# A change to a kernel

A Trainium2 kernel in raw Bass. Each change is traced through the code before it is run; then its result is given, and at the end why.

## The inputs

The reference program's inputs, by name, type and shape:

~~~text
x: float32 [100000, 64]
src: int32 [50000]
dst: int32 [50000]
edge_attr_16: float32 [50000, 16]
L0_gnn_W_l: float32 [64, 64]
L0_gnn_b_l: float32 [64]
L0_gnn_W_r: float32 [64, 64]
L0_gnn_b_r: float32 [64]
L0_gnn_W_e: float32 [16, 64]
L0_gnn_att: float32 [4, 16]
L0_gnn_bias: float32 [64]
L0_gnn_gamma: float32 [64]
L0_gnn_beta: float32 [64]
L1_gnn_W: float32 [64, 64]
L1_gnn_b: float32 [64]
~~~

## The kernel

This version passes the check below. Parts that the changes do not touch are left out, as marked.

~~~python
from contextlib import ExitStack
import concourse.bass as bass
from concourse import mybir
F32 = mybir.dt.float32
I32 = mybir.dt.int32
U32 = mybir.dt.uint32
ALU = mybir.AluOpType
ACT = mybir.ActivationFunctionType
AX_X = mybir.AxisListType.X
P = 128
N = 100000
E = 50000
D = 64
ED = 16
H = 4
C = D // H
TILES = 49
BLOCKS = -(-E // (P * TILES))
EP = BLOCKS * P * TILES
GROUP = 7
GROUPS = TILES // GROUP
ALLT = BLOCKS * TILES
CNT = D
DEN = D + 1
REC = D + 1 + H
ROW = D + 1
ROWS = 24
DVE_ROWS = 4
CHUNK = P * ROWS
CHUNKS = -(-N // CHUNK)
ZROWS = -(-N // (P * BLOCKS * GROUPS))
NT = P * ZROWS * BLOCKS * GROUPS
BIG = 1.0e30
SKIP = float(1 << 20)
LN_EPS = 1e-5
BN_EPS = 1e-5
SLOPE = 0.2
RSQRT_MAGIC = float(0x5F3759DF)
def build(nc, x, src, dst, ea, W_l, b_l, W_r, b_r, W_e, att, bias, gamma, beta, W2, b2, agg, x1t, out):
    ctx = ExitStack()
    with ctx:
        def sb(name, shape, dt=F32):
            return ctx.enter_context(nc.sbuf_tensor(name, shape, dt))
        def psum(name, shape):
            return ctx.enter_context(nc.psum_tensor(name, shape, F32))
        def sem(name):
            return ctx.enter_context(nc.semaphore(name))
        waits_passed = sem("waits_passed")
        def wait_alone(eng, signal, count):
            eng.wait_ge(signal, count)
            eng.sem_inc(waits_passed, 1)
# ... lines 52 to 63 left out
        ones = sb("ones", [1, P])
        eps = sb("eps", [P, 1])
        w_h = sb("w_h", [P, 2 * D])
        w_ea = sb("w_ea", [GROUP * ED + 2, GROUP * 2 * D])
        w_2 = sb("w_2", [P, 2 * D])
        block_last = sb("block_last", [1, BLOCKS], I32)
        chunk_first = sb("chunk_first", [1, CHUNKS], I32)
        blocks_f = sb("blocks_f", [1, CHUNKS])
        blocks_needed = sb("blocks_needed", [1, CHUNKS], I32)
        att_b = sb("att_b", [P, D])
        b2_b = sb("b2_b", [P, D])
        bn_b = sb("bn_b", [P, D])
        b_rows = sb("b_rows", [1, 512])
        stat_sum = sb("stat_sum", [1, 2 * D])
        ea_in = [sb(f"ea_in{s}", [P, GROUP * ED + 2]) for s in range(2)]
        ea_t = sb("ea_t", [GROUP * ED + 2, P])
        stats = sb("stats", [P, 2 * GROUP, 6])
        small = [sb(f"small{j}", [P, 7, 2 * GROUP]) for j in range(3)]
        small = [small[g % 2] for g in range(GROUPS - 1)] + [small[2]]
# ... lines 83 to 89 left out
        statd = sb("statd", [P, ROWS, 6])
        nw = [sb(f"nw{s}", [P, 8, ROWS]) for s in range(2)]
        work = sb("work", [P, 8 * ROWS * ROW + 3 * ROWS * D])
        def pieces(sizes, at=0):
            views = []
            for n in sizes:
                views.append(work[:, at:at + n])
                at += n
            return views
        dense = pieces([ROWS * ROW] * 8 + [ROWS * D] * 3)
        xd, ad, od, hd, sT = dense[0:3], dense[3:6], dense[6:8], dense[8:10], dense[10]
        vecs, bn, bn_ab = (sT[0:1, a * D:b * D].rearrange("p (j c) -> p j c", c=D) for a, b in ((0, 3), (3, 11), (11, 13)))
        edge_sizes = [2 * GROUP * D] * (GROUPS + 2) + [GROUP * P, GROUP * D, TILES * D] + [TILES * H] * 5 + \
            [3 * TILES * H, H * (TILES + 1), TILES]
        edge = pieces(edge_sizes)
        zero = work[:, sum(edge_sizes):sum(edge_sizes) + ZROWS * ROW]
        dst_i, prev_i, next_i = (v.bitcast(I32) for v in pieces([ALLT] * 3))
        block_in = work[0:1, 3 * ALLT:3 * ALLT + CHUNKS * BLOCKS].rearrange("p (m k) -> p m k", k=BLOCKS)
        xg = edge[0:GROUPS]
        edge = edge[GROUPS - 3:]
        sq = edge[3].rearrange("p (t c) -> p t c", c=D)
        hn, hT = edge[4], edge[5]
        zs = edge[6].rearrange("p (t c) -> p t c", c=D)
# ... lines 113 to 119 left out
        ps_z = psum("ps_z", [P, 1536])
        ps_e = psum("ps_e", [P, 512])
        ps_c = psum("ps_c", [P, 512])
        ps_o = [ps_t[0:1, 1024:1024 + D], ps_z[0:1, 1024:1024 + D]]
        def t3(ap, c):
            return ap.rearrange("p (t c) -> p t c", c=c)
        def rows_of(ap):
            return t3(ap, ROW)[:, :, 0:D]
        def over_c(ap, n):
            return ap.unsqueeze(len(ap.shape)).to_broadcast(list(ap.shape) + [n])
        def over_r(ap, n):
            return ap.unsqueeze(1).to_broadcast([ap.shape[0], n] + list(ap.shape[1:]))
        edges_in = sem("edges_in")
# ... lines 133 to 137 left out
        with nc.Block() as block:
            @block.sync
            def _(sp):
                def per_edge(ap):
                    return ap.rearrange("(k p t) -> p k t", p=P, t=TILES)
                def tile3(t):
                    return t[:, 0:ALLT].rearrange("p (k t) -> p k t", t=TILES)
                sp.dma_start(tile3(dst_i), per_edge(dst[1:1 + EP])).then_inc(edges_in, 16)
                sp.dma_start(tile3(prev_i), per_edge(dst[0:EP])).then_inc(edges_in, 16)
                sp.dma_start(tile3(next_i), per_edge(dst[2:2 + EP])).then_inc(edges_in, 16)
                sp.dma_start(tile3(src_i), per_edge(src)).then_inc(edges_in, 16)
                every = dst[1:1 + EP].rearrange("(k r) -> k r", r=P * TILES)
                sp.dma_start(block_last[:, :], every[:, P * TILES - 1:P * TILES].rearrange("k o -> o k"),
                             allow_slow_non_contiguous=True).then_inc(edges_in, 16)
            @block.scalar
            def _(act):
                act.wait_ge(cleared, 4)
                act.dma_start(w_h[0:D, 0:D], W_l).then_inc(weights_in, 16)
                act.dma_start(w_h[0:D, D:2 * D], W_l).then_inc(weights_in, 16)
                act.dma_start(w_h[D:2 * D, D:2 * D], W_r).then_inc(weights_in, 16)
                for j in range(GROUP):
                    act.dma_start(w_ea[j * ED:(j + 1) * ED, j * 2 * D + D:(j + 1) * 2 * D], W_e).then_inc(weights_in, 16)
                k0 = GROUP * ED
                for j in range(GROUP):
                    act.dma_start(w_ea[k0:k0 + 1, j * 2 * D:j * 2 * D + D], b_l.unsqueeze(0)).then_inc(weights_in, 16)
                    act.dma_start(w_ea[k0:k0 + 1, j * 2 * D + D:(j + 1) * 2 * D], b_l.unsqueeze(0)).then_inc(weights_in, 16)
                    act.dma_start(w_ea[k0 + 1:k0 + 2, j * 2 * D + D:(j + 1) * 2 * D], b_r.unsqueeze(0)).then_inc(weights_in, 16)
                act.dma_start(w_2[0:D, 0:D], W2).then_inc(weights_in, 16)
                act.dma_start(w_2[D:2 * D, D:2 * D], W2).then_inc(weights_in, 16)
                act.dma_start(att_b[:, :], att.rearrange("h c -> (h c)").partition_broadcast(P)).then_inc(weights_in, 16)
                act.dma_start(b2_b[:, :], b2.partition_broadcast(P)).then_inc(weights_in, 16)
                act.wait_ge(weights_in, 16 * (3 + GROUP + 3 * GROUP + 4))
            @block.gpsimd
            def _(pool):
                pool.memset(ident[:, :], 0.0).then_inc(ident_zero, 1)
                pool.wait_ge(ident_zero, 1)
                pool.affine_select(out=ident[:, :], in_=ident[:, :], compare_op=ALU.not_equal, fill=1.0,
                                   base=0, pattern=[[-1, P]], channel_multiplier=1).then_inc(ident_zero, 1)
                pool.iota(chunk_first[:, :], pattern=[[-CHUNK, CHUNKS]], base=(CHUNKS - 1) * CHUNK,
                          channel_multiplier=0).then_inc(chunks_known, 1)
                pool.wait_ge(chunks_known, 1)
                pool.memset(chunk_first[:, 0:1], N - CHUNK).then_inc(chunks_known, 1)
                pool.wait_ge(ident_zero, 2)
            @block.vector
            def _(dve):
                dve.memset(zero, 0.0).then_inc(cleared, 1)
                dve.memset(w_h[:, :], 0.0).then_inc(cleared, 1)
                dve.memset(w_ea[:, :], 0.0).then_inc(cleared, 1)
                dve.memset(w_2[:, :], 0.0).then_inc(cleared, 1)
                dve.memset(ones[:, :], 1.0)
                dve.memset(eps[:, :], LN_EPS)
                dve.memset(stat_sum[:, :], 0.0)
                dve.memset(run_m[:, :], -BIG)
                dve.memset(run_v[:, :], 0.0)
                for s in range(2):
                    dve.memset(ea_in[s][:, GROUP * ED:GROUP * ED + 2], 1.0)
                dve.memset(src_i[:, ALLT:ALLT + TILES], 0)
                dve.memset(dstg_i[:, ALLT:ALLT + TILES], 0)
                dve.wait_ge(edges_in, 80)
                dve.wait_ge(chunks_known, 2)
                dve.tensor_tensor(same[:, :], dst_i[:, :], prev_i[:, :], ALU.is_equal)
                dve.tensor_tensor(is_end[:, :], dst_i[:, :], next_i[:, :], ALU.not_equal)
                dve.tensor_tensor(block_in, over_r(block_last[:, :], CHUNKS),
                                  over_c(chunk_first[:, :], BLOCKS), ALU.is_ge)
                before = t3(prev_i[:, :], TILES)[:, :, 0]
                dve.tensor_tensor(t3(first[:, :], TILES), t3(dst_i[:, :], TILES), over_c(before, TILES), ALU.is_equal)
                dve.tensor_scalar(dstg_i[:, 0:ALLT], dst_i[:, :], float(N - 1), None, ALU.min)
                dve.drain()
                dve.reduce_sum(blocks_f[:, :], block_in, AX_X)
                dve.tensor_scalar(dis_dst[:, :], is_end[:, :], -SKIP, SKIP, ALU.mult, ALU.add)
                dve.drain()
                dve.tensor_copy(blocks_needed[:, :], blocks_f[:, :])
                dve.tensor_tensor(row_i[:, :], dst_i[:, :], dis_dst[:, :], ALU.add)
                dve.drain()
        def slot_use(k, g):
            return k * (GROUPS - GROUPS // 2) + g // 2 if g % 2 == 0 else k * (GROUPS // 2) + g // 2
        def norm_sums(dve, st, out, n):
            half = D // 2
            dve.tensor_tensor(out[:, 0, 0:n], st[:, 0:n, 1], st[:, 0:n, 4], ALU.add)
            dve.tensor_tensor(out[:, 1, 0:n], st[:, 0:n, 1], st[:, 0:n, 4], ALU.subtract)
            dve.tensor_tensor(out[:, 6, 0:n], st[:, 0:n, 2], st[:, 0:n, 5], ALU.add)
            dve.drain()
            dve.tensor_tensor(out[:, 1, 0:n], out[:, 1, 0:n], out[:, 1, 0:n], ALU.mult)
            dve.drain()
            return dve.scalar_tensor_tensor(out=out[:, 2, 0:n], in0=out[:, 1, 0:n], scalar=half / 2.0,
                                            in1=out[:, 6, 0:n], op0=ALU.mult, op1=ALU.add)
        def scan_over_partitions(dve, row, run, n, op0, op1, ps):
            dve.tensor_copy(row[0:n, :], ps[0:n, 0:2 * P])
            dve.tensor_copy(run[0:n, 0:1], run[0:n, P:P + 1])
            dve.drain()
            return dve.tensor_tensor_scan(run[0:n, 1:P + 1], row[0:n, P:2 * P], row[0:n, 0:P], run[0:n, 0:1], op0, op1)
# ... lines 229 to 250 left out
        sum_rows_t = sem("sum_rows_t")
        sum_run = sem("sum_run")
        sum_carry = sem("sum_carry")
        o_ready = sem("o_ready")
        o_squared = sem("o_squared")
        stats_psum = sem("stats_psum")
        def over_groups(eng, group, finish_block, before):
            def one_block(k, last):
                for g in range(1, GROUPS):
                    group(k, g)
                before(k, last)
                if not last:
                    group(k + 1, 0)
                finish_block(k)
            group(0, 0)
            with eng.Fori(0, BLOCKS - 1) as k:
                one_block(k, False)
            one_block(BLOCKS - 1, True)
        with nc.Block() as block:
            @block.sync
            def _(sp):
                ea_r = ea.rearrange("(k p t) c -> k p (t c)", p=P, t=TILES)
                with sp.Fori(0, BLOCKS) as k:
                    for g in range(GROUPS):
                        s, use = g % 2, slot_use(k, g)
                        sp.wait_ge(ea_turned[s], use + 1)
                        sp.dma_start(ea_in[s][:, 0:GROUP * ED],
                                     ea_r[bass.ds(k, 1), :, g * GROUP * ED:(g + 1) * GROUP * ED]
                                     .rearrange("k p c -> p (k c)")).then_inc(ea_landed[s], 16)
                        sp.dma_start(agg[bass.ds((k * GROUPS + g) * (P * ZROWS), P * ZROWS), :]
                                     .rearrange("(p r) c -> p (r c)", p=P), zero).then_inc(agg_zeroed, 16)
                sp.wait_ge(agg_zeroed, 16 * BLOCKS * GROUPS)
            @block.gpsimd
            def _(pool):
                with pool.Fori(0, BLOCKS) as k:
                    for g in range(GROUPS):
                        s = g
                        wait_alone(pool, idx_staged, k * GROUPS + (g + 1))
                        wait_alone(pool, xg_free[g], k + 1)
                        for t in range(GROUP):
                            for side in range(2):
                                a = (2 * t + side) * D
                                i = side * GROUP + t
                                pool.indirect_dma_start(
                                    xg[s][:, a:a + D], None, x,
                                    bass.IndirectOffsetOnAxis(ap=idx_stage[s][:, i:i + 1].bitcast(U32), axis=0),
                                    bounds_check=N - 1, oob_is_err=False).then_inc(gathered[s], 16)
            @block.scalar
            def _(act):
                def normalize(k, g):
                    s, n = g, k * GROUPS + (g + 1)
                    act.wait_ge(var_ready, n)
                    act.activation(small[g][:, 3, :], small[g][:, 2, :], ACT.Sqrt, bias=eps[:, :],
                                   scale=1.0 / D).then_inc(std_ready, 1)
                    act.wait_ge(scale_ready, n)
                    act.wait_ge(hT_psum, n)
# ... lines 307 to 324 left out
                def group(k, g):
                    normalize(k, g)
                    if g:
                        take_z(k, g - 1)
                    take_turned(k, g)
                def finish_block(k):
                    act.wait_ge(expo_in, k + 1)
                    act.activation(expo, expo, ACT.Exp).then_inc(expo_out, 1)
                    wait_alone(act, o_ready, k + 1)
                    act.activation(t3(wide, D), rec[:, bass.ds(k * TILES, TILES), 0:D], ACT.Square).then_inc(o_squared, 1)
                over_groups(act, group, finish_block, lambda k, last: take_z(k, GROUPS - 1))
            @block.tensor
# ... lines 337 to 382 left out
            def _(dve):
                def stage_indices(k, g):
                    a = k * TILES + g * GROUP
                    dve.tensor_copy(idx_stage[g][:, 0:GROUP], src_i[:, bass.ds(a, GROUP)])
                    dve.tensor_copy(idx_stage[g][:, GROUP:2 * GROUP], dstg_i[:, bass.ds(a, GROUP)]).then_inc(idx_staged, 1)
                def layer_norm(k, g):
                    s, n = g, k * GROUPS + (g + 1)
                    dve.wait_ge(gathered[g], (k + 1) * (2 * GROUP * 16))
                    stage_indices(k + 1, g)
                    for r in range(2 * GROUP):
                        dve.bn_stats(stats[:, r, :], xg[s][:, r * D:(r + 1) * D])
                    dve.drain()
                    norm_sums(dve, stats, small[g], 2 * GROUP).then_inc(var_ready, 1)
                    dve.wait_ge(std_ready, n)
                    dve.reciprocal(small[g][:, 4, :], small[g][:, 3, :])
                    dve.drain()
                    dve.scalar_tensor_tensor(out=small[g][:, 5, :], in0=small[g][:, 0, :], scalar=-0.5, in1=small[g][:, 4, :],
                                             op0=ALU.mult, op1=ALU.mult).then_inc(scale_ready, 1)
# ... lines 401 to 415 left out
                dve.sem_inc(z_ready, 1)
                def add_stats(k):
                    dve.wait_ge(stats_psum, k + 1)
                    for j in range(2):
                        part = stat_sum[:, j * D:(j + 1) * D]
                        dve.tensor_tensor(part, part, ps_o[j], ALU.add)
                def group(k, g):
                    if g == 1:
                        layer_norm(k, 1)
                    if 0 < g < GROUPS - 1:
                        layer_norm(k, g + 1)
                    if g:
                        logits(k, g - 1)
                def before_next(k, last):
                    if not last:
                        layer_norm(k + 1, 0)
                    logits(k, GROUPS - 1)
                def finish_block(k):
                    blk = bass.ds(k * TILES, TILES)
                    add_stats(k)
# ... lines 436 to 445 left out
                    dve.wait_ge(max_rows_t, k + 1)
                    scan_over_partitions(dve, row_m, run_m, H, ALU.add, ALU.max, ps_c).then_inc(max_run, 1)
                    dve.wait_ge(max_carry, k + 1)
                    dve.tensor_copy(mx[:, :, 0], ps_e[:, 0:H])
# ... lines 450 to 459 left out
                    dve.drain()
                    dve.tensor_scalar(expo, expo, 0.0, None, ALU.min).then_inc(expo_in, 1)
                    dve.wait_ge(expo_out, k + 1)
                    dve.tensor_tensor(rfac[:, :, :], expo[:, 0, :, :], over_r(same[:, blk], H), ALU.mult)
# ... lines 464 to 500 left out
                    dve.reciprocal(wide_d[:, :, :], wide_d[:, :, :])
                    dve.drain()
                    dve.tensor_tensor(heads, heads, over_c(wide_d[:, :, :], C), ALU.mult).then_inc(o_ready, 1)
                for j in range(2):
                    dve.memset(ps_o[j], 0.0)
                dve.drain()
                layer_norm(0, 0)
                over_groups(dve, group, finish_block, before_next)
                add_stats(BLOCKS)
                dve.drain()
        def chunk_at(ap, w, m):
            start = N - CHUNK if isinstance(m, int) and m == 0 else (CHUNKS - 1 - m) * CHUNK if isinstance(m, int) \
                else (CHUNKS - 1) * CHUNK - m * CHUNK
            return ap[bass.ds(start, CHUNK), :].rearrange("(p r) c -> p (r c)", p=P)
        def over_chunks(eng, step):
            def fixed(m):
                def at(lag):
                    c = m - lag
                    return (c, c % 2, c // 2, c % 3, c // 3) if 0 <= c < CHUNKS else None
                return at
            def looped(i, j):
                def at(lag):
                    c = j - lag
                    return (i * 6 + c, c % 2, i * 3 + c // 2, c % 3, i * 2 + c // 3)
                return at
            for m in range(3):
                step(fixed(m))
            assert (CHUNKS - 3) % 6 == 0
            with eng.Fori(0, (CHUNKS - 3) // 6) as i:
                for j in range(3, 9):
                    step(looped(i, j))
            for m in range(CHUNKS, CHUNKS + 2):
                step(fixed(m))
        def first_use(u):
            return isinstance(u, int) and u == 0
        def dense_sems(tag):
            return {n: [sem(f"{tag}_{n}{s}") for s in range(slots)]
                    for n, slots in (("landed", 3), ("free", 3), ("made", 2), ("stored", 2))}
        def dense_loads(sp, q, table, w, tiles, stored_blocks):
            def load(at):
                if at(0):
                    m, _, _, s, u = at(0)
                    sp.wait_ge(q["free"][s], u + 1)
                    sp.dma_start(tiles[s][:, 0:ROWS * w], chunk_at(table, w, m)).then_inc(q["landed"][s], 16)
                    sp.wait_ge(stored_blocks, sp.value_load(blocks_needed[0:1, bass.ds(m, 1)], min_val=1, max_val=BLOCKS))
                    sp.dma_start(ad[s], chunk_at(agg, ROW, m)).then_inc(q["landed"][s], 16)
            over_chunks(sp, load)
        def dense_store(eng, q, table, w, chunk):
            m, s, u, _, _ = chunk
            eng.wait_ge(q["made"][s], u + 1)
            eng.dma_start(chunk_at(table, w, m), od[s][:, 0:ROWS * w]).then_inc(q["stored"][s], 16)
            if first_use(u) and s == 0:
                eng.wait_ge(q["stored"][0], 16)
        def scatter_blocks(pool, stored, stored_blocks, block_ready=None):
            def finished(j):
                pool.wait_ge(stored[j % 2], 16 * TILES * (j // 2 + 1))
                pool.sem_inc(stored_blocks, 1)
            for j, k in enumerate(range(BLOCKS - 1, -1, -1)):
                if block_ready is not None:
                    pool.wait_ge(block_ready, j + 1)
                for t in range(TILES):
                    a = k * TILES + t
                    pool.indirect_dma_start(
                        agg, bass.IndirectOffsetOnAxis(ap=row_i[:, a:a + 1].bitcast(U32), axis=0),
                        rec[:, a, 0:ROW], None, bounds_check=N - 1, oob_is_err=False).then_inc(stored[j % 2], 16)
                    if j and t == 2:
                        finished(j - 1)
            finished(BLOCKS - 1)
        def row_stats(dve, tile, w, s):
            for r in range(ROWS):
                dve.bn_stats(statd[:, r, :], tile[:, r * w:r * w + D])
            dve.drain()
            return norm_sums(dve, statd, nw[s], ROWS)
        def normalize_rows(act, tile, w, s, rows):
            for r in rows:
                last = act.activation(hd[s][:, r * D:(r + 1) * D], tile[:, r * w:r * w + D], ACT.Relu,
                                      bias=nw[s][:, 5, r:r + 1], scale=nw[s][:, 4, r:r + 1])
            return last
        def scale_rows(dve, tile, w, s):
            for r in range(DVE_ROWS):
                dve.tensor_scalar(hd[s][:, r * D:(r + 1) * D], tile[:, r * w:r * w + D],
                                  nw[s][:, 4, r:r + 1], nw[s][:, 5, r:r + 1], ALU.mult, ALU.add)
        cnt_std = sem("cnt_std")
        bn_var = sem("bn_var")
        bn_std = sem("bn_std")
        bn_row = sem("bn_row")
        bn_psum = sem("bn_psum")
        o_stored = [sem(f"o_stored{j}") for j in range(2)]
        o_blocks = sem("o_blocks")
        o_scaled = sem("o_scaled")
        vecs_in = sem("vecs_in")
        vecs_copied = sem("vecs_copied")
        x1_sum = sem("x1_sum")
        x1_scale = sem("x1_scale")
        x1_h = sem("x1_h")
        x1_z = sem("x1_z")
        x1_gelu = sem("x1_gelu")
        q = dense_sems("x1")
        with nc.Block() as block:
            @block.gpsimd
            def _(pool):
                scatter_blocks(pool, o_stored, o_blocks, o_scaled)
            @block.sync
            def _(sp):
                for j, v in enumerate((bias, gamma, beta)):
                    sp.dma_start(vecs[:, j, :], v.unsqueeze(0)).then_inc(vecs_in, 16)
                dense_loads(sp, q, x, D, xd, o_blocks)
            @block.tensor
            def _(pe):
                pe.wait_ge(bn_row, 1)
                pe.matmul(ps_c[:, 0:2 * D], ones[:, :], bn_ab[:, :, :].rearrange("p j c -> p (j c)"),
                          start=True, stop=True).then_inc(bn_psum, 1)
                pe.wait_ge(vecs_copied, 1)
                def step(at):
                    if at(0):
                        m, s, _, _, _ = at(0)
                        pe.wait_ge(x1_gelu, m + 1)
                        for j in range(ROWS * D // 512):
                            pe.matmul(ps_z[:, j * 512:(j + 1) * 512], ones[:, :], b_rows[:, :], start=True, stop=False)
                        pe.wait_ge(x1_z, m + 1)
                        for j in range(ROWS * D // 512):
                            last = pe.matmul(ps_z[:, j * 512:(j + 1) * 512], ident[:, :], hd[s][:, j * 512:(j + 1) * 512],
                                             start=False, stop=True)
                        last.then_inc(x1_sum, 1)
                over_chunks(pe, step)
            @block.scalar
            def _(act):
                act.sem_inc(x1_gelu, 1)
                act.wait_ge(bn_var, 1)
                act.activation(bn[:, 4, :], bn[:, 1, :], ACT.Sqrt, bias=eps[0:1, :], scale=1.0).then_inc(bn_std, 1)
                act.activation(dis_dst[:, :], rec[:, :, CNT], ACT.Copy, bias=1.0, scale=1.0)
                act.drain()
                act.activation(dis_dst[:, :], dis_dst[:, :], ACT.Sqrt).then_inc(cnt_std, 1)
                def step(at):
                    if at(0):
                        m, s, _, s3, _ = at(0)
                        act.wait_ge(x1_scale, m + 1)
                        normalize_rows(act, xd[s3], D, s, range(0, ROWS // 2))
                    if at(1):
                        m, s, _, _, _ = at(1)
                        act.wait_ge(x1_sum, m + 1)
                        act.activation(hd[s], ps_z[:, :], ACT.Gelu).then_inc(x1_gelu, 1)
                    if at(0):
                        m, s, _, s3, _ = at(0)
                        normalize_rows(act, xd[s3], D, s, range(ROWS // 2, ROWS)).then_inc(x1_h, 1)
                    if at(2):
                        dense_store(act, q, x1t, ROW, at(2))
                over_chunks(act, step)
                for s in range(2):
                    act.wait_ge(q["stored"][s], 16 * ((CHUNKS + 1 - s) // 2))
            @block.vector
            def _(dve):
# ... lines 653 to 667 left out
                dve.drain()
                dve.tensor_tensor(bn[:, 7, :], bn[:, 6, :], bn_ab[:, 0, :], ALU.mult)
                dve.drain()
                dve.tensor_tensor(bn_ab[:, 1, :], bn[:, 7, :], vecs[:, 2, :], ALU.add).then_inc(bn_row, 1)
                dve.wait_ge(bn_psum, 1)
                dve.tensor_copy(bn_b[:, :], ps_c[:, 0:D])
                dve.tensor_copy(t3(b_rows[:, :], D), over_r(bn_ab[:, 1, :], 512 // D))
                dve.wait_ge(cnt_std, 1)
                dve.reciprocal(dis_dst[:, :], dis_dst[:, :])
                dve.drain().then_inc(vecs_copied, 1)
                dve.tensor_scalar(rec[:, :, CNT], dis_dst[:, :], -1.0, None, ALU.add)
                for j in range(BLOCKS - 1, -1, -1):
                    part = rec[:, j * TILES:(j + 1) * TILES, 0:D]
                    dve.tensor_tensor(part, part, over_r(bn_b[:, :], TILES), ALU.mult).then_inc(o_scaled, 1)
                dve.drain()
                def sums(chunk):
                    m, s, _, s3, u3 = chunk
                    dve.wait_ge(q["landed"][s3], (u3 + 1) * 32)
                    row_stats(dve, xd[s3], D, s)
                def scale_shift(chunk):
                    m, s, _, s3, u3 = chunk
                    v, y, t = nw[s][:, 3, :], nw[s][:, 4, :], nw[s][:, 6, :]
                    dve.drain()
                    dve.tensor_scalar(v, nw[s][:, 2, :], 1.0 / D, LN_EPS, ALU.mult, ALU.add)
                    dve.drain()
                    dve.tensor_scalar(t.bitcast(I32), v.bitcast(I32), 1, None, ALU.arith_shift_right)
                    dve.drain()
                    dve.tensor_scalar(y.bitcast(I32), t.bitcast(I32), -1.0, RSQRT_MAGIC, ALU.mult, ALU.add)
                    dve.drain()
                    for _ in range(3):
                        dve.scalar_tensor_tensor(out=t, in0=y, scalar=-0.5, in1=y, op0=ALU.mult, op1=ALU.mult)
                        dve.drain()
                        dve.tensor_tensor(t, t, v, ALU.mult)
                        dve.drain()
                        dve.scalar_tensor_tensor(out=y, in0=t, scalar=1.5, in1=y, op0=ALU.add, op1=ALU.mult)
                        dve.drain()
                    dve.scalar_tensor_tensor(out=nw[s][:, 5, :], in0=nw[s][:, 0, :], scalar=-0.5,
                                             in1=y, op0=ALU.mult, op1=ALU.mult).then_inc(x1_scale, 1)
                def add_h(chunk):
                    m, s, _, s3, _ = chunk
                    dve.wait_ge(x1_h, m + 1)
                    dve.tensor_tensor(t3(hd[s], D), t3(hd[s], D), rows_of(ad[s3]), ALU.add).then_inc(x1_z, 1)
                def add_x(chunk):
                    m, s, u, s3, _ = chunk
                    if not first_use(u):
                        dve.wait_ge(q["stored"][s], u * 16)
                    dve.tensor_scalar(t3(od[s], ROW)[:, :, D], t3(ad[s3], ROW)[:, :, CNT], 1.0, None, ALU.add)
                    dve.wait_ge(x1_gelu, m + 2)
                    dve.tensor_tensor(rows_of(od[s]), t3(xd[s3][:, 0:ROWS * D], D), t3(hd[s], D), ALU.add)
                    dve.drain().then_inc(q["made"][s], 1)
                    dve.drain().then_inc(q["free"][s3], 1)
                def step(at):
                    if at(0):
                        sums(at(0))
                    if at(2):
                        add_x(at(2))
                    if at(0):
                        scale_shift(at(0))
                    if at(1):
                        add_h(at(1))
                for s in range(3):
                    dve.sem_inc(q["free"][s], 1)
# ... lines 730 to 741 left out
        with nc.Block() as block:
            @block.gpsimd
            def _(pool):
                with pool.Fori(0, BLOCKS) as k:
                    for g in range(GROUPS):
                        s = g
                        wait_alone(pool, idx2_staged, k * GROUPS + (g + 1))
                        wait_alone(pool, x1g_free[g], k + 1)
                        for t in range(GROUP):
                            pool.indirect_dma_start(
                                xg[s][:, t * ROW:(t + 1) * ROW], None, x1t,
                                bass.IndirectOffsetOnAxis(ap=idx_stage[s][:, t:t + 1].bitcast(U32), axis=0),
                                bounds_check=N - 1, oob_is_err=False).then_inc(gathered2[s], 16)
            @block.scalar
            def _(act):
                with act.Fori(0, BLOCKS) as k:
                    for g in range(GROUPS):
                        s, n = g, k * GROUPS + (g + 1)
                        act.wait_ge(var2_ready, n)
                        act.activation(small[g][:, 3, 0:GROUP], small[g][:, 2, 0:GROUP], ACT.Sqrt, bias=eps[:, :],
                                       scale=1.0 / D).then_inc(std2_ready, 1)
                        wait_alone(act, scale2_ready, n)
                        for r in range(GROUP):
                            last = act.activation(rec[:, bass.ds(k * TILES + (g * GROUP + r), 1), 0:D]
                                                  .rearrange("p t c -> p (t c)"), xg[s][:, r * ROW:r * ROW + D], ACT.Relu,
                                                  bias=small[g][:, 5, r:r + 1], scale=small[g][:, 4, r:r + 1])
                        last.then_inc(h2_ready, 1)
                        act.drain().then_inc(x1g_free[s], 1)
            @block.tensor
            def _(pe):
                with pe.Fori(0, BLOCKS) as k:
                    wait_alone(pe, rows2, k + 1)
                    for j in range(2):
                        last = pe.transpose(ps_c[0:D, j * P:(j + 1) * P], pk[:, j, 0:D], ident[:, :])
                    last.then_inc(rows2_t, 1)
                    wait_alone(pe, run2, k + 1)
                    pe.transpose(ps_e[:, 0:D], run_v[0:D, 0:P], ident[0:D, 0:D]).then_inc(carry2, 1)
# ... lines 779 to 836 left out
        with nc.Block() as block:
            @block.gpsimd
            def _(pool):
                scatter_blocks(pool, m_stored, m_blocks)
            @block.sync
            def _(sp):
                dense_loads(sp, f, x1t, ROW, xd, m_blocks)
            @block.scalar
            def _(act):
                def step(at):
                    if at(0):
                        m, s, u, s3, _ = at(0)
                        act.wait_ge(out_var, m + 1)
                        act.activation(nw[s][:, 3, 0:ROWS], nw[s][:, 2, 0:ROWS], ACT.Sqrt, bias=eps[:, :],
                                       scale=1.0 / D).then_inc(out_std, 1)
                        act.wait_ge(out_scale, m + 1)
                        if not first_use(u):
                            act.wait_ge(s_psum, m - 1)
                        normalize_rows(act, xd[s3], ROW, s, range(DVE_ROWS, ROWS // 2))
                    if at(1):
                        m = at(1)[0]
                        act.wait_ge(s_psum, m + 1)
                        act.activation(sT, ps_t[:, :], ACT.Copy).then_inc(sT_ready, 1)
                    if at(0):
                        m, s, u, s3, _ = at(0)
                        normalize_rows(act, xd[s3], ROW, s, range(ROWS // 2, ROWS)).then_inc(out_h, 1)
                    if at(2):
                        dense_store(act, f, out, D, at(2))
                over_chunks(act, step)
                for s in range(2):
                    act.wait_ge(f["stored"][s], 16 * ((CHUNKS + 1 - s) // 2))
            @block.tensor
            def _(pe):
                def step(at):
                    if at(0):
                        m, s, _, _, _ = at(0)
                        wait_alone(pe, out_s, m + 1)
                        for j in range(ROWS // 2):
                            last = pe.transpose(ps_t[:, j * P:(j + 1) * P], hd[s][:, j * P:(j + 1) * P], ident[:, :])
                        last.then_inc(s_psum, 1)
                        pe.wait_ge(y_taken, m + 1)
                        pe.wait_ge(sT_ready, m + 1)
                        for j in range(ROWS // 2):
                            last = pe.matmul(ps_z[:, j * P:(j + 1) * P], sT[:, j * P:(j + 1) * P], w_2[:, :],
                                             start=True, stop=True)
                        last.then_inc(y_psum, 1)
                over_chunks(pe, step)
            @block.vector
            def _(dve):
                def sums(chunk):
                    m, s, _, s3, u3 = chunk
                    dve.wait_ge(f["landed"][s3], (u3 + 1) * 32)
                    row_stats(dve, xd[s3], ROW, s).then_inc(out_var, 1)
                def scale_shift(chunk):
                    m, s, u, s3, u3 = chunk
                    dis, rstd, inv_deg = t3(xd[s3], ROW)[:, :, D], nw[s][:, 6, 0:ROWS], nw[s][:, 7, 0:ROWS]
                    scale, shift = nw[s][:, 4, 0:ROWS], nw[s][:, 5, 0:ROWS]
                    dve.tensor_tensor(inv_deg, dis, dis, ALU.mult)
                    dve.wait_ge(out_std, m + 1)
                    dve.reciprocal(rstd, nw[s][:, 3, 0:ROWS])
                    dve.drain()
                    dve.tensor_tensor(scale, rstd, inv_deg, ALU.mult)
                    dve.drain()
                    dve.scalar_tensor_tensor(out=shift, in0=nw[s][:, 0, 0:ROWS], scalar=-0.5, in1=scale,
                                             op0=ALU.mult, op1=ALU.mult)
                    dve.drain().then_inc(out_scale, 1)
                    if not first_use(u):
                        dve.wait_ge(s_psum, m - 1)
                    scale_rows(dve, xd[s3], ROW, s)
                def add_sum(chunk):
                    m, s, _, s3, _ = chunk
                    dve.wait_ge(out_h, m + 1)
                    dve.scalar_tensor_tensor(out=t3(hd[s], D), in0=t3(hd[s], D), scalar=0.0, in1=rows_of(ad[s3]),
                                             op0=ALU.max, op1=ALU.add).then_inc(out_s, 1)
                def add_bias(chunk):
                    m, s, u, s3, _ = chunk
                    if not first_use(u):
                        dve.wait_ge(f["stored"][s], u * 16)
                    dve.tensor_tensor(t3(od[s][:, 0:ROWS * D], D), rows_of(xd[s3]), over_r(b2_b[:, :], ROWS), ALU.add)
                    dve.drain().then_inc(f["free"][s3], 1)
                def finish(chunk):
                    m, s, _, _, _ = chunk
                    dve.wait_ge(y_psum, m + 1)
                    dve.tensor_tensor(od[s][:, 0:ROWS * D], od[s][:, 0:ROWS * D], ps_z[:, :], ALU.add)\
                        .then_inc(f["made"][s], 1)
                    dve.drain().then_inc(y_taken, 1)
                def step(at):
                    if at(0):
                        sums(at(0))
                        scale_shift(at(0))
                    if at(1):
                        add_sum(at(1))
                    if at(2):
                        finish(at(2))
                    if at(1):
                        add_bias(at(1))
                for s in range(3):
                    dve.sem_inc(f["free"][s], 1)
                dve.sem_inc(y_taken, 1)
                over_chunks(dve, step)
_INS = ["x", "src", "dst", "edge_attr_16", "L0_gnn_W_l", "L0_gnn_b_l", "L0_gnn_W_r", "L0_gnn_b_r", "L0_gnn_W_e",
        "L0_gnn_att", "L0_gnn_bias", "L0_gnn_gamma", "L0_gnn_beta", "L1_gnn_W", "L1_gnn_b"]
def kernel(**inputs):
# ... lines 940 to 948 left out
    aps = [nc.dram_tensor(f"in_{n}", arrays[n].shape, mybir.dt.from_np(arrays[n].dtype), kind="ExternalInput").ap()
           for n in _INS]
    agg = nc.dram_tensor("agg", (NT, ROW), F32, kind="Internal").ap()
    x1t = nc.dram_tensor("x1t", (N, ROW), F32, kind="Internal").ap()
    out = nc.dram_tensor("out_x", (N, D), F32, kind="ExternalOutput").ap()
# ... lines 954 to 957 left out
~~~

## The check

Each version is built for the chip and then run in the instruction-level simulator with its race detector on. The run must end, and the outputs must be finite and agree with the reference within bounds. A version can fail by a data race, a semaphore race, a deadlock, NaN or inf, wrong values, a read of memory that it has not written, or a refusal by the build. The simulator fills memory that was never written with NaN and refuses most reads of bytes that still belong to an earlier tile.

## Change 1, to the kernel above

~~~diff
--- before.py
+++ after.py
@@ -26,8 +26,11 @@
 ROW = D + 1
 ROWS = 24
 DVE_ROWS = 4
+DVE_ROWS_X = 8
 CHUNK = P * ROWS
 CHUNKS = -(-N // CHUNK)
+X_CHUNKS = (CHUNKS - 1) // BLOCKS
+assert X_CHUNKS * BLOCKS == CHUNKS - 1 and X_CHUNKS < GROUPS
 ZROWS = -(-N // (P * BLOCKS * GROUPS))
 NT = P * ZROWS * BLOCKS * GROUPS
 BIG = 1.0e30
@@ -35,7 +38,6 @@
 LN_EPS = 1e-5
 BN_EPS = 1e-5
 SLOPE = 0.2
-RSQRT_MAGIC = float(0x5F3759DF)
 def build(nc, x, src, dst, ea, W_l, b_l, W_r, b_r, W_e, att, bias, gamma, beta, W2, b2, agg, x1t, out):
     ctx = ExitStack()
     with ctx:
@@ -73,7 +75,8 @@
         att_b = sb("att_b", [P, D])
         b2_b = sb("b2_b", [P, D])
         bn_b = sb("bn_b", [P, D])
-        b_rows = sb("b_rows", [1, 512])
+        b_rows = w_ea[0:1, 0:512]
+        norm_x = sb("norm_x", [P, 2, CHUNKS * ROWS])
         stat_sum = sb("stat_sum", [1, 2 * D])
         ea_in = [sb(f"ea_in{s}", [P, GROUP * ED + 2]) for s in range(2)]
         ea_t = sb("ea_t", [GROUP * ED + 2, P])
@@ -103,6 +106,7 @@
             [3 * TILES * H, H * (TILES + 1), TILES]
         edge = pieces(edge_sizes)
         zero = work[:, sum(edge_sizes):sum(edge_sizes) + ZROWS * ROW]
+        x_rows = work[:, sum(edge_sizes) + ZROWS * ROW:][:, 0:ROWS * D]
         dst_i, prev_i, next_i = (v.bitcast(I32) for v in pieces([ALLT] * 3))
         block_in = work[0:1, 3 * ALLT:3 * ALLT + CHUNKS * BLOCKS].rearrange("p (m k) -> p m k", k=BLOCKS)
         xg = edge[0:GROUPS]
@@ -209,17 +213,23 @@
                 dve.tensor_copy(blocks_needed[:, :], blocks_f[:, :])
                 dve.tensor_tensor(row_i[:, :], dst_i[:, :], dis_dst[:, :], ALU.add)
                 dve.drain()
+        def chunk_at(ap, w, m):
+            start = N - CHUNK if isinstance(m, int) and m == 0 else (CHUNKS - 1 - m) * CHUNK if isinstance(m, int) \
+                else (CHUNKS - 1) * CHUNK - m * CHUNK
+            return ap[bass.ds(start, CHUNK), :].rearrange("(p r) c -> p (r c)", p=P)
         def slot_use(k, g):
             return k * (GROUPS - GROUPS // 2) + g // 2 if g % 2 == 0 else k * (GROUPS // 2) + g // 2
-        def norm_sums(dve, st, out, n):
+        def norm_sums(dve, st, out, n, mean2=None, var_d=None):
             half = D // 2
-            dve.tensor_tensor(out[:, 0, 0:n], st[:, 0:n, 1], st[:, 0:n, 4], ALU.add)
+            mean2 = out[:, 0, 0:n] if mean2 is None else mean2
+            var_d = out[:, 2, 0:n] if var_d is None else var_d
+            dve.tensor_tensor(mean2, st[:, 0:n, 1], st[:, 0:n, 4], ALU.add)
             dve.tensor_tensor(out[:, 1, 0:n], st[:, 0:n, 1], st[:, 0:n, 4], ALU.subtract)
             dve.tensor_tensor(out[:, 6, 0:n], st[:, 0:n, 2], st[:, 0:n, 5], ALU.add)
             dve.drain()
             dve.tensor_tensor(out[:, 1, 0:n], out[:, 1, 0:n], out[:, 1, 0:n], ALU.mult)
             dve.drain()
-            return dve.scalar_tensor_tensor(out=out[:, 2, 0:n], in0=out[:, 1, 0:n], scalar=half / 2.0,
+            return dve.scalar_tensor_tensor(out=var_d, in0=out[:, 1, 0:n], scalar=half / 2.0,
                                             in1=out[:, 6, 0:n], op0=ALU.mult, op1=ALU.add)
         def scan_over_partitions(dve, row, run, n, op0, op1, ps):
             dve.tensor_copy(row[0:n, :], ps[0:n, 0:2 * P])
@@ -254,6 +264,8 @@
         o_ready = sem("o_ready")
         o_squared = sem("o_squared")
         stats_psum = sem("stats_psum")
+        x_landed = sem("x_landed")
+        x_taken = sem("x_taken")
         def over_groups(eng, group, finish_block, before):
             def one_block(k, last):
                 for g in range(1, GROUPS):
@@ -270,8 +282,12 @@
             @block.sync
             def _(sp):
                 ea_r = ea.rearrange("(k p t) c -> k p (t c)", p=P, t=TILES)
+                sp.dma_start(x_rows, chunk_at(x, D, 0)).then_inc(x_landed, 16)
                 with sp.Fori(0, BLOCKS) as k:
                     for g in range(GROUPS):
+                        if g < X_CHUNKS:
+                            sp.wait_ge(x_taken, k * X_CHUNKS + (g + 1))
+                            sp.dma_start(x_rows, chunk_at(x, D, k * X_CHUNKS + (g + 1))).then_inc(x_landed, 16)
                         s, use = g % 2, slot_use(k, g)
                         sp.wait_ge(ea_turned[s], use + 1)
                         sp.dma_start(ea_in[s][:, 0:GROUP * ED],
@@ -419,6 +435,13 @@
                     for j in range(2):
                         part = stat_sum[:, j * D:(j + 1) * D]
                         dve.tensor_tensor(part, part, ps_o[j], ALU.add)
+                def sums_of_x(m):
+                    dve.wait_ge(x_landed, (m + 1) * 16)
+                    for r in range(ROWS):
+                        dve.bn_stats(statd[:, r, :], x_rows[:, r * D:(r + 1) * D])
+                    dve.drain().then_inc(x_taken, 1)
+                    at = bass.ds(m * ROWS, ROWS)
+                    norm_sums(dve, statd, nw[0], ROWS, norm_x[:, 1, at], norm_x[:, 0, at])
                 def group(k, g):
                     if g == 1:
                         layer_norm(k, 1)
@@ -426,6 +449,8 @@
                         layer_norm(k, g + 1)
                     if g:
                         logits(k, g - 1)
+                    if g >= GROUPS - X_CHUNKS:
+                        sums_of_x(k * X_CHUNKS + (g - GROUPS + X_CHUNKS + 1))
                 def before_next(k, last):
                     if not last:
                         layer_norm(k + 1, 0)
@@ -504,14 +529,11 @@
                 for j in range(2):
                     dve.memset(ps_o[j], 0.0)
                 dve.drain()
+                sums_of_x(0)
                 layer_norm(0, 0)
                 over_groups(dve, group, finish_block, before_next)
                 add_stats(BLOCKS)
                 dve.drain()
-        def chunk_at(ap, w, m):
-            start = N - CHUNK if isinstance(m, int) and m == 0 else (CHUNKS - 1 - m) * CHUNK if isinstance(m, int) \
-                else (CHUNKS - 1) * CHUNK - m * CHUNK
-            return ap[bass.ds(start, CHUNK), :].rearrange("(p r) c -> p (r c)", p=P)
         def over_chunks(eng, step):
             def fixed(m):
                 def at(lag):
@@ -535,7 +557,7 @@
             return isinstance(u, int) and u == 0
         def dense_sems(tag):
             return {n: [sem(f"{tag}_{n}{s}") for s in range(slots)]
-                    for n, slots in (("landed", 3), ("free", 3), ("made", 2), ("stored", 2))}
+                    for n, slots in (("landed", 3), ("sums_landed", 3), ("free", 3), ("made", 2), ("stored", 2))}
         def dense_loads(sp, q, table, w, tiles, stored_blocks):
             def load(at):
                 if at(0):
@@ -543,7 +565,7 @@
                     sp.wait_ge(q["free"][s], u + 1)
                     sp.dma_start(tiles[s][:, 0:ROWS * w], chunk_at(table, w, m)).then_inc(q["landed"][s], 16)
                     sp.wait_ge(stored_blocks, sp.value_load(blocks_needed[0:1, bass.ds(m, 1)], min_val=1, max_val=BLOCKS))
-                    sp.dma_start(ad[s], chunk_at(agg, ROW, m)).then_inc(q["landed"][s], 16)
+                    sp.dma_start(ad[s], chunk_at(agg, ROW, m)).then_inc(q["sums_landed"][s], 16)
             over_chunks(sp, load)
         def dense_store(eng, q, table, w, chunk):
             m, s, u, _, _ = chunk
@@ -576,11 +598,12 @@
                 last = act.activation(hd[s][:, r * D:(r + 1) * D], tile[:, r * w:r * w + D], ACT.Relu,
                                       bias=nw[s][:, 5, r:r + 1], scale=nw[s][:, 4, r:r + 1])
             return last
-        def scale_rows(dve, tile, w, s):
-            for r in range(DVE_ROWS):
+        def scale_rows(dve, tile, w, s, rows):
+            for r in range(rows):
                 dve.tensor_scalar(hd[s][:, r * D:(r + 1) * D], tile[:, r * w:r * w + D],
                                   nw[s][:, 4, r:r + 1], nw[s][:, 5, r:r + 1], ALU.mult, ALU.add)
         cnt_std = sem("cnt_std")
+        x_std = sem("x_std")
         bn_var = sem("bn_var")
         bn_std = sem("bn_std")
         bn_row = sem("bn_row")
@@ -616,7 +639,7 @@
                         m, s, _, _, _ = at(0)
                         pe.wait_ge(x1_gelu, m + 1)
                         for j in range(ROWS * D // 512):
-                            pe.matmul(ps_z[:, j * 512:(j + 1) * 512], ones[:, :], b_rows[:, :], start=True, stop=False)
+                            pe.matmul(ps_z[:, j * 512:(j + 1) * 512], ones[:, :], b_rows, start=True, stop=False)
                         pe.wait_ge(x1_z, m + 1)
                         for j in range(ROWS * D // 512):
                             last = pe.matmul(ps_z[:, j * 512:(j + 1) * 512], ident[:, :], hd[s][:, j * 512:(j + 1) * 512],
@@ -631,18 +654,21 @@
                 act.activation(dis_dst[:, :], rec[:, :, CNT], ACT.Copy, bias=1.0, scale=1.0)
                 act.drain()
                 act.activation(dis_dst[:, :], dis_dst[:, :], ACT.Sqrt).then_inc(cnt_std, 1)
+                act.activation(norm_x[:, 0, :], norm_x[:, 0, :], ACT.Sqrt, bias=eps[:, :], scale=1.0 / D)\
+                    .then_inc(x_std, 1)
                 def step(at):
                     if at(0):
-                        m, s, _, s3, _ = at(0)
+                        m, s, _, s3, u3 = at(0)
                         act.wait_ge(x1_scale, m + 1)
-                        normalize_rows(act, xd[s3], D, s, range(0, ROWS // 2))
+                        act.wait_ge(q["landed"][s3], (u3 + 1) * 16)
+                        normalize_rows(act, xd[s3], D, s, range(DVE_ROWS_X, (DVE_ROWS_X + ROWS) // 2))
                     if at(1):
                         m, s, _, _, _ = at(1)
                         act.wait_ge(x1_sum, m + 1)
                         act.activation(hd[s], ps_z[:, :], ACT.Gelu).then_inc(x1_gelu, 1)
                     if at(0):
                         m, s, _, s3, _ = at(0)
-                        normalize_rows(act, xd[s3], D, s, range(ROWS // 2, ROWS)).then_inc(x1_h, 1)
+                        normalize_rows(act, xd[s3], D, s, range((DVE_ROWS_X + ROWS) // 2, ROWS)).then_inc(x1_h, 1)
                     if at(2):
                         dense_store(act, q, x1t, ROW, at(2))
                 over_chunks(act, step)
@@ -671,7 +697,7 @@
                 dve.tensor_tensor(bn_ab[:, 1, :], bn[:, 7, :], vecs[:, 2, :], ALU.add).then_inc(bn_row, 1)
                 dve.wait_ge(bn_psum, 1)
                 dve.tensor_copy(bn_b[:, :], ps_c[:, 0:D])
-                dve.tensor_copy(t3(b_rows[:, :], D), over_r(bn_ab[:, 1, :], 512 // D))
+                dve.tensor_copy(t3(b_rows, D), over_r(bn_ab[:, 1, :], 512 // D))
                 dve.wait_ge(cnt_std, 1)
                 dve.reciprocal(dis_dst[:, :], dis_dst[:, :])
                 dve.drain().then_inc(vecs_copied, 1)
@@ -680,33 +706,27 @@
                     part = rec[:, j * TILES:(j + 1) * TILES, 0:D]
                     dve.tensor_tensor(part, part, over_r(bn_b[:, :], TILES), ALU.mult).then_inc(o_scaled, 1)
                 dve.drain()
-                def sums(chunk):
+                dve.wait_ge(x_std, 1)
+                dve.reciprocal(norm_x[:, 0, :], norm_x[:, 0, :])
+                dve.drain()
+                dve.scalar_tensor_tensor(out=norm_x[:, 1, :], in0=norm_x[:, 1, :], scalar=-0.5, in1=norm_x[:, 0, :],
+                                         op0=ALU.mult, op1=ALU.mult)
+                dve.drain()
+                def scale_shift(chunk):
+                    m, s, u, s3, u3 = chunk
+                    if not first_use(u):
+                        dve.wait_ge(x1_sum, m - 1)
+                    dve.tensor_copy(nw[s][:, 4:6, 0:ROWS],
+                                    norm_x[:, :, bass.ds(m * ROWS, ROWS)])
+                    dve.drain().then_inc(x1_scale, 1)
+                    dve.wait_ge(q["landed"][s3], (u3 + 1) * 16)
+                    scale_rows(dve, xd[s3], D, s, DVE_ROWS_X)
+                def add_h(chunk):
                     m, s, _, s3, u3 = chunk
-                    dve.wait_ge(q["landed"][s3], (u3 + 1) * 32)
-                    row_stats(dve, xd[s3], D, s)
-                def scale_shift(chunk):
-                    m, s, _, s3, u3 = chunk
-                    v, y, t = nw[s][:, 3, :], nw[s][:, 4, :], nw[s][:, 6, :]
-                    dve.drain()
-                    dve.tensor_scalar(v, nw[s][:, 2, :], 1.0 / D, LN_EPS, ALU.mult, ALU.add)
-                    dve.drain()
-                    dve.tensor_scalar(t.bitcast(I32), v.bitcast(I32), 1, None, ALU.arith_shift_right)
-                    dve.drain()
-                    dve.tensor_scalar(y.bitcast(I32), t.bitcast(I32), -1.0, RSQRT_MAGIC, ALU.mult, ALU.add)
-                    dve.drain()
-                    for _ in range(3):
-                        dve.scalar_tensor_tensor(out=t, in0=y, scalar=-0.5, in1=y, op0=ALU.mult, op1=ALU.mult)
-                        dve.drain()
-                        dve.tensor_tensor(t, t, v, ALU.mult)
-                        dve.drain()
-                        dve.scalar_tensor_tensor(out=y, in0=t, scalar=1.5, in1=y, op0=ALU.add, op1=ALU.mult)
-                        dve.drain()
-                    dve.scalar_tensor_tensor(out=nw[s][:, 5, :], in0=nw[s][:, 0, :], scalar=-0.5,
-                                             in1=y, op0=ALU.mult, op1=ALU.mult).then_inc(x1_scale, 1)
-                def add_h(chunk):
-                    m, s, _, s3, _ = chunk
+                    dve.wait_ge(q["sums_landed"][s3], (u3 + 1) * 16)
                     dve.wait_ge(x1_h, m + 1)
-                    dve.tensor_tensor(t3(hd[s], D), t3(hd[s], D), rows_of(ad[s3]), ALU.add).then_inc(x1_z, 1)
+                    dve.scalar_tensor_tensor(out=t3(hd[s], D), in0=t3(hd[s], D), scalar=0.0, in1=rows_of(ad[s3]),
+                                             op0=ALU.max, op1=ALU.add).then_inc(x1_z, 1)
                 def add_x(chunk):
                     m, s, u, s3, _ = chunk
                     if not first_use(u):
@@ -717,8 +737,6 @@
                     dve.drain().then_inc(q["made"][s], 1)
                     dve.drain().then_inc(q["free"][s3], 1)
                 def step(at):
-                    if at(0):
-                        sums(at(0))
                     if at(2):
                         add_x(at(2))
                     if at(0):
@@ -885,7 +903,7 @@
             def _(dve):
                 def sums(chunk):
                     m, s, _, s3, u3 = chunk
-                    dve.wait_ge(f["landed"][s3], (u3 + 1) * 32)
+                    dve.wait_ge(f["landed"][s3], (u3 + 1) * 16)
                     row_stats(dve, xd[s3], ROW, s).then_inc(out_var, 1)
                 def scale_shift(chunk):
                     m, s, u, s3, u3 = chunk
@@ -902,9 +920,10 @@
                     dve.drain().then_inc(out_scale, 1)
                     if not first_use(u):
                         dve.wait_ge(s_psum, m - 1)
-                    scale_rows(dve, xd[s3], ROW, s)
+                    scale_rows(dve, xd[s3], ROW, s, DVE_ROWS)
                 def add_sum(chunk):
-                    m, s, _, s3, _ = chunk
+                    m, s, _, s3, u3 = chunk
+                    dve.wait_ge(f["sums_landed"][s3], (u3 + 1) * 16)
                     dve.wait_ge(out_h, m + 1)
                     dve.scalar_tensor_tensor(out=t3(hd[s], D), in0=t3(hd[s], D), scalar=0.0, in1=rows_of(ad[s3]),
                                              op0=ALU.max, op1=ALU.add).then_inc(out_s, 1)
~~~

### Trace

1. The diff in order.
 - Constants: `DVE_ROWS_X = 8`, `X_CHUNKS`, an assert; `RSQRT_MAGIC` goes.
 - `b_rows` becomes a view of `w_ea`; `norm_x` is new, [128, 2, CHUNKS*ROWS].
 - `x_rows` is a view in `work` after `zero`.
 - `chunk_at` moves up; `norm_sums` gains two optional outputs.
 - Semaphores `x_landed`, `x_taken`; sync's edge loop loads `x_rows`; vector gains `sums_of_x`, called before the loop and in `group`.
 - `dense_sems` gains `sums_landed`; `dense_loads` splits its increments.
 - `scale_rows` gets a row count; `x_std` is new; scalar takes a Sqrt over `norm_x`.
 - x1 phase on vector: `sums` and the Newton steps go; `scale_shift` copies from `norm_x`; `add_h` clamps at 0.
 - Output phase: waits follow the split.

2. Constants. CHUNK = 128*24 = 3072, CHUNKS = ceil(100000/3072) = 33. BLOCKS = ceil(50000/6272) = 8. X_CHUNKS = 32//8 = 4; 4*8 = 32 and 4 < 7, so the assert holds. ZROWS = ceil(100000/7168) = 14.

3. Does `x_rows` fit in `work`? `work` has 8*1560 + 3*1536 = 17088 floats. `edge_sizes` sums to 9*896 + 896 + 448 + 3136 + 980 + 588 + 200 + 49 = 14361. `zero` takes 14*65 = 910, ending at 15271. `x_rows` ends at 16807, inside 17088. It overlaps `sT` (from 15552) and so `vecs`, but those are first loaded in the later Block, and every `x_rows` load is awaited by a `sums_of_x` in this one. Lines 113 to 119 are left out and might name more of `work`.

4. `b_rows` on `w_ea[0:1, 0:512]`: width 7*128 = 896 holds 512. It is written in the x1 phase by `dve.tensor_copy(t3(b_rows, D), ...)`, followed by `dve.drain().then_inc(vecs_copied, 1)`, on which the tensor engine waits before its matmul. `w_ea` carries the edge weights, whose use belongs to the edge Block. Closed by that order.

5. `norm_x` adds 2*792*4 = 6336 B per partition, less the 2048 B of `b_rows`. Several allocations are left out, so the total cannot be formed.

6. Index coverage of `norm_x`. `sums_of_x(0)` runs ahead of the loop. In `group`, `g >= 3` gives m = 4k + g - 2: g = 3, 4, 5, 6 give 4k+1 to 4k+4. k = 0 covers 1 to 4, k = 7 covers 29 to 32. With m = 0 that is all 33, each written once before the Sqrt reads the tile. `chunk_at` at m = 32 starts at row 0. Coverage is complete provided the loops run through.

7. The handshake between sync and vector. Sync: `sp.dma_start(x_rows, chunk_at(x, D, 0))`, then for g < 4 `sp.wait_ge(x_taken, k * X_CHUNKS + (g + 1))` before loading chunk 4k+g+1. Vector: `dve.wait_ge(x_landed, (m + 1) * 16)`, the statistics, then `dve.drain().then_inc(x_taken, 1)`. Only one x load is in flight at any time, so each count of 16 belongs to a known DMA and there is no overwrite of rows still being read. As buffer protection the pair is sound.

8. Does the pair also make progress? First trips by hand on sync.
 - k = 0, g = 0: waits for x_taken >= 1. `sums_of_x(0)` comes before `layer_norm(0, 0)` and needs only the first load, so this passes. Chunk 1 is loaded; then `ea_turned[0]`, the load of ea(0,0), and a zeroing store.
 - k = 0, g = 1: waits for x_taken >= 2. That is the increment of `sums_of_x(1)`. The wait stands ahead of `sp.wait_ge(ea_turned[s], use + 1)` and the load of ea(0,1) in program order, so sync cannot issue ea(0,1) until vector has finished `sums_of_x(1)`.

9. Where does vector run `sums_of_x(1)`? In `group(0, 3)`, since `if g >= GROUPS - X_CHUNKS` means g >= 3, and last in that body. Before it vector executes:
 - group(0,1): layer_norm(0,1), layer_norm(0,2), logits(0,0);
 - group(0,2): layer_norm(0,3), logits(0,1);
 - group(0,3): layer_norm(0,4), logits(0,2), then `sums_of_x(1)`.
 So logits(0,1) and logits(0,2) must complete first.

10. Does logits(0,1) depend on ea(0,1)? The bodies of `logits` and `take_z` and the tensor engine's stream are left out, partly or wholly. What is printed: `w_ea` holds `W_e` and the biases for a product with `ea_t`, the transposed `ea_in`; scalar's `take_z(k, g - 1)` takes z of a group, and vector's `logits(k, g - 1)` works on the same group. The attention score needs the edge term inside z before a nonlinearity (`SLOPE`), so z of group 1 needs the edge features of group 1. The only printed load of them is sync's, `ea_r[bass.ds(k, 1), :, g * GROUP * ED:(g + 1) * GROUP * ED]`, counted on `ea_landed[s]`. A prefetch by one group is not there: at iteration g sync loads group g itself.

11. The cycle, then: sync at (0,1) waits for x_taken = 2; vector reaches that increment only after logits(0,1); logits(0,1) waits for z of group 1; that product waits for ea(0,1); ea(0,1) sits behind sync's wait. x_taken stays at 1. Could double buffering of `ea_in` break it? Two slots exist, but slot 1 is filled by the very DMA that is blocked, so no. Could vector overtake its own waits? The Trainium skill gives the vector queue as strict FIFO, so no. It is independent of timing: every schedule stops here.

12. Remaining places, briefly. x1 `scale_shift`: `wait_ge(x1_sum, m - 1)` for m = 2 requires one finished chunk, number 0, the last user of `nw[0]` and `hd[0]`; `add_x(m-2)` precedes on vector itself. Rows 0 to 7 are scaled on vector, 8 to 15 and 16 to 23 on scalar: all 24. Rows 0 to 7 skip Relu, and `op0=ALU.max` with 0.0 in `add_h` restores it. Drains follow the reciprocal and the shift. Each `landed` and `sums_landed` count is now 16 per use, matching (u3+1)*16. `add_x` reads `ad` two steps on, after `add_h` waited for it. In the output phase the same split is consistent.

13. Weighing. The arithmetic, the views and the dense-phase waits close on the printed lines; the `work` tail and the SBUF total rest partly on unseen lines. The finding of step 11 is met in the first edge block, at its second group, on all schedules, and its only unseen link is that a group's logits use that group's edge features. A build refusal over space would come earlier but nothing printed points to it. The forecast is a hang: sync and vector waiting on each other through `x_taken` and the edge-feature load.

Verdict before the run: it deadlocks (chance of passing: 5 in 100).

### Result

The version deadlocked.

~~~text
DeadlockException: Deadlock detected!
simulate(): machine quiescent with 9 timeline(s) still parked — deadlock:
  Core 0: DVE waits for ACT, ACT waits for PE, PE waits for SP, SP waits for DVE.
  The program has branches, so an instruction said to be still to come may never run.
  Core 0: DVE is stuck at I-2367 (Reciprocal, kernel.py:413): std_ready (Sem127) is 2 and must be >= 3. ACT I-718 (Activation, kernel.py:319) adds 1 on each pass of its loop, and ACT is stuck in that loop at I-756; 12 more instructions would add to it.
  Core 0: ACT is stuck at I-756 (Activation, kernel.py:338): ea_turned1 (Sem125) is 1 and must be >= 2. PE I-1236 (Matmult, kernel.py:361) would add 1, but PE is stuck at it; 5 more instructions would add to it.
  Core 0: PE is stuck at I-1236 (Matmult, kernel.py:361): ea_landed1 (Sem123) is 0 and must be >= 16. SP I-214 (DMACopy, kernel.py:293) would add 16, but comes 6 instructions after I-195, where SP is stuck; 2 more instructions would add to it.
  Core 0: SP is stuck at I-195 (RegisterAlu, just before kernel.py:290): x_taken (Sem150) is 1 and must be >= 2. DVE I-2500 (Drain, just before kernel.py:226) would add 1, but comes 106 instructions after I-2367, where DVE is stuck; 7 more instructions would add to it.
  Core 0: PL is stuck at I-446 (EventS
~~~

## Trying a fix

Steps 8 to 11 found this cycle. SP at kernel.py:290 has `x_taken` 1 and needs 2, holding back the copy at line 293, so `ea_landed1` stays 0 and `ea_turned1` 1. DVE already stops at `std_ready` 2 of 3, in `layer_norm(0, 2)`. The last line, for PL, is cut.

~~~diff
--- before.py
+++ after.py
@@ -286,7 +286,4 @@
                 with sp.Fori(0, BLOCKS) as k:
                     for g in range(GROUPS):
-                        if g < X_CHUNKS:
-                            sp.wait_ge(x_taken, k * X_CHUNKS + (g + 1))
-                            sp.dma_start(x_rows, chunk_at(x, D, k * X_CHUNKS + (g + 1))).then_inc(x_landed, 16)
                         s, use = g % 2, slot_use(k, g)
                         sp.wait_ge(ea_turned[s], use + 1)
@@ -296,4 +293,8 @@
                         sp.dma_start(agg[bass.ds((k * GROUPS + g) * (P * ZROWS), P * ZROWS), :]
                                      .rearrange("(p r) c -> p (r c)", p=P), zero).then_inc(agg_zeroed, 16)
+                        if g >= GROUPS - X_CHUNKS:
+                            m = k * X_CHUNKS + (g - GROUPS + X_CHUNKS + 1)
+                            sp.wait_ge(x_taken, m)
+                            sp.dma_start(x_rows, chunk_at(x, D, m)).then_inc(x_landed, 16)
                 sp.wait_ge(agg_zeroed, 16 * BLOCKS * GROUPS)
             @block.gpsimd
~~~

At group g of 3 to 6 sync issues its edge load first, then waits for `x_taken` of 4k+g-2. Vector gives that count by the end of `group(k, g - 1)`, or in the block before when g is 3, which needs only edge loads already issued. Chunks 1 to 32 are still loaded once each. The left-out users of `work` and the dense phases, which the hang kept from running, are the remaining risk; their printed waits close. Chance of passing: 77 in 100.

The patched version passed the check.

The run confirms that the ring is gone and that the later phases pass in the simulator; the patched version was not run on a chip. It cures the fault and keeps the change, but sync's edge load of group g + 1 can now be held by vector's `group(k, g - 1)`. That this count needs only edge loads already issued rests partly on left-out lines of scalar and tensor; the passing run bears it out. The forecast's "in the block before when g is 3" fails at k = 0: there `sums_of_x(0)` precedes the loop.

## Why change 1 failed

The deciding rule is issue order: on one queue, a load that the consumer needs before it posts a count must not stand behind the wait for that count. It comes from the code and the message.

Before the change, sync's loop waited only on `ea_turned`, and no wait on `x_taken` stood in front of an edge load.

A chip would likely hang too (not run): the Trainium skill on debugging hangs names an unsatisfiable set of semaphore waits as a cause.

The trace in hindsight. Steps 8 to 11 decided it: sync's wait for 2 blocks the edge load of group 1.

Step 11 routes the ring through "logits(0,1)". That dependence likely holds, but vector stops earlier, in `layer_norm(0, 2)`, because scalar is parked on the turned edge features. Likewise step 13's "only unseen link" is not the one met: the met link runs through scalar's and tensor's left-out code.

Step 12's "requires one finished chunk" is false: `x1_sum` comes from the matmul, before Gelu and `add_x` use `hd`. `add_x`, with its `x1_gelu` wait, covers that.

The counts in steps 2, 3, 5 and 6 recount correctly. The first result settles the build doubt of step 13: the program was built. The patched version's pass bears out that the unseen users of `work` and the dense phases hid no second fault that the check finds.

To carry over. When a new buffer hand-back wait is put into an existing load loop, find where the consumer posts each count and check that no load which the consumer needs before that point sits behind the wait on the same queue.
